# A change to a kernel

A Trainium2 kernel in raw Bass. Each change is traced through the code before it is run; then its result is given, and at the end why.

## The inputs

The reference program's inputs, by name, type and shape:

~~~text
L0_attn_x: float32 [16, 512, 128]
L0_attn_Wq: float32 [128, 128]
L0_attn_Wk: float32 [128, 128]
L0_attn_Wv: float32 [128, 128]
L0_attn_Wproj: float32 [128, 128]
L0_attn_lambda_q1: float32 [4]
L0_attn_lambda_k1: float32 [4]
L0_attn_lambda_q2: float32 [4]
L0_attn_lambda_k2: float32 [4]
L0_ffn_ln1_w: float32 [128]
L0_ffn_ln2_w: float32 [128]
L0_ffn_Wq: float32 [128, 128]
L0_ffn_Wk: float32 [128, 32]
L0_ffn_Wv: float32 [128, 32]
L0_ffn_Wo: float32 [128, 128]
L0_ffn_Wr: float32 [128, 8]
L0_ffn_Wg: float32 [8, 128, 256]
L0_ffn_Wu: float32 [8, 128, 256]
L0_ffn_Wd: float32 [8, 256, 128]
L1_attn_Wq: float32 [8, 128, 128]
L1_attn_bq: float32 [8, 128]
L1_attn_Wk: float32 [8, 128, 128]
L1_attn_bk: float32 [8, 128]
L1_attn_Wv: float32 [8, 128, 128]
L1_attn_bv: float32 [8, 128]
L1_attn_Wo: float32 [8, 128, 128]
L1_attn_bo: float32 [8, 128]
L1_attn_ln1_s: float32 [8, 128]
L1_attn_ln1_b: float32 [8, 128]
L1_attn_W1: float32 [8, 128, 512]
L1_attn_b1: float32 [8, 512]
L1_attn_W2: float32 [8, 512, 128]
L1_attn_b2: float32 [8, 128]
L1_attn_ln2_s: float32 [8, 128]
L1_attn_ln2_b: float32 [8, 128]
L1_ffn_fast_b: float32 [16, 16]
L1_ffn_w_fc: float32 [512, 128]
L1_ffn_w_proj: float32 [128, 512]
L1_ffn_u: float32 [512, 16]
L1_ffn_v: float32 [16, 128]
L1_ffn_gate: float32 []
~~~

## The kernel

This version passes the check below. Parts that the changes do not touch are left out, as marked.

~~~python
from contextlib import ExitStack
import concourse.bass as bass
from concourse import mybir
F32 = mybir.dt.float32
BF16 = mybir.dt.bfloat16
F32R = mybir.dt.float32r
ALU = mybir.AluOpType
ACT = mybir.ActivationFunctionType
AX = mybir.AxisListType
P = 128
SEQ = 512
NT = SEQ // P
# ... lines 13 to 18 left out
LN_EPS = 1e-5
OFF_DIAG = {0: (512, 384), 2: (896, 128), 1: (1024, 256)}
HEAD_COLS = 1280
E = 8
REGION = 16 * SEQ + SEQ
TILES = 39
SPARE = 7
# ... lines 26 to 37 stand in the diff
    RING = 5
    BUF = 3
# ... lines 40 to 47 left out
    with ExitStack() as ctx:
        def sb(name, shape, dt=F32):
            return ctx.enter_context(nc.sbuf_tensor("ga_" + name, shape, dt))
        def sem(name):
            own.append(nc.alloc_semaphore(name="ga_" + name))
            return own[-1]
# ... lines 54 to 59 left out
        xn = sb("xn", [P, NT, P])
# ... lines 61 to 77 left out
        mT = sb("mT", [48, SEQ], BF16)
        oT = sb("oT", [P, SEQ])
# ... lines 80 to 115 stand in the diff
        S = ctx.enter_context(nc.psum_tensor("ga_S", [P, 6, 512], F32))
        O = ctx.enter_context(nc.psum_tensor("ga_O", [P, 512], F32))
        M = ctx.enter_context(nc.psum_tensor("ga_M", [P, 512], F32))
# ... lines 119 to 126 left out
        xT_filled = sem("xT_filled")
# ... lines 128 to 165 left out
        clipped = sem("clipped")
        squared = sem("squared")
        row_ready = sem("row_ready")
        h_turned = sem("h_turned")
        h_copied = sem("h_copied")
        logits_filled = sem("logits_filled")
        logits_taken = sem("logits_taken")
        sel_ready = sem("sel_ready")
        ranks_filled = sem("ranks_filled")
        ranks_taken = sem("ranks_taken")
        slots_ready = sem("slots_ready")
        scattered = [sem("scattered0"), sem("scattered1")]
# ... lines 178 to 185 stand in the diff
            return 0 <= c < NB
        def score_banks(u):
# ... lines 188 to 192 left out
        def pe_program(pe):
# ... lines 194 to 265 left out
            def turn_h(r):
                bank_free()
                pe.wait_ge(row_ready, r + 1)
                for t in range(NT):
                    last = pe.transpose(M[:, t * P:(t + 1) * P], rows[:, r % 2, t, 0:P],
                                        C["ident"][:, :])
                last.then_inc(h_turned, 1)
                taken[0] = (h_copied, r + 1)
            def route(r):
                bank_free()
                for t in range(NT):
                    last = pe.matmul(M[:, t * E:(t + 1) * E], hT[:, t * P:(t + 1) * P], wr[:, :],
                                     start=(t == 0), stop=(t == NT - 1), skip_group_check=True)
                last.then_inc(logits_filled, 1)
                taken[0] = (logits_taken, r + 1)
            def rank(r):
                bank_free()
                pe.wait_ge(sel_ready, r + 1)
                pe.matmul(M[:, 0:NT * E], matsb[:, 0, :], sel[:, :, :], start=True, stop=False,
                          skip_group_check=True)
                for t in range(1, NT):
                    pe.matmul(M[:, t * E:NT * E], matsb[:, 1, :], sel[:, 0:NT - t, :], start=False,
                              stop=False, skip_group_check=True)
                for t in range(NT):
                    last = pe.matmul(M[:, NT * E:NT * E + E], matsb[:, 1, :], sel[:, t, :],
                                     start=False, stop=(t == NT - 1), skip_group_check=True)
                last.then_inc(ranks_filled, 1)
                taken[0] = (ranks_taken, r + 1)
# ... lines 294 to 372 left out
            project_q(1)
# ... lines 374 to 380 stand in the diff
                    m = 8 * b + s + 1 + AHEAD
# ... lines 382 to 439 left out
        def act_program(act):
# ... lines 441 to 473 left out
            def squares(p):
                act.wait_ge(clipped, p + 1)
                if p:
                    act.wait_ge(row_ready, p)
                for t in range(NT):
                    last = act.activation(junk[:, t, :], tile_of(H, p, t), ACT.Square,
                                          accum_out=ss[:, t:t + 1])
                last.then_inc(squared, 1)
            def copy_h(r):
                act.wait_ge(h_turned, r + 1)
                if r:
                    act.wait_ge(logits_filled, r)
                act.activation(hT[:, :], M[:, :], ACT.Copy).then_inc(h_copied, 1)
# ... lines 487 to 509 left out
            def ratios(r):
                act.wait_ge(gap_ready, r + 1)
                if r >= 2:
                    act.wait_ge(scattered[r % 2], 16 * 2 * NT * (r // 2))
# ... lines 514 to 520 stand in the diff
                    attending = 0 <= n < 8 * NB
# ... lines 522 to 545 left out
                    if s == 5 and exists(c3):
# ... lines 547 to 553 stand in the diff
                pool.wait_ge(stats_ready, c)
                pool.tensor_tensor(rstd[:, 0, :], mv[:, :, 1], C["ln_eps"][:, :], ALU.add)
                pool.drain()
                pool.tensor_tensor(rstd[:, 0, :], rstd[:, 0, :], C["half"][:, 0:NT], ALU.pow)
# ... lines 558 to 564 left out
                pool.tensor_tensor(rstd[:, 1, :], rstd[:, 1, :], C["half"][:, 0:NT], ALU.pow)
# ... lines 566 to 596 left out
            def clip(p):
                pool.wait_ge(sum_done, p + 1)
                h = H[:, 4 * p:4 * p + 4, :]
                pool.tensor_scalar(h, h, 100.0, -100.0, ALU.min, ALU.max).then_inc(clipped, 1)
            def make_rows(p):
                pool.wait_ge(squared, p + 1)
                pool.tensor_scalar(ss[:, :], ss[:, :], 1.0 / P, LN_EPS, ALU.mult, ALU.add)
                pool.drain()
                pool.tensor_tensor(ss[:, :], ss[:, :], C["half"][:, 0:NT], ALU.pow)
                pool.drain()
                if p >= 2:
                    pool.wait_ge(h_turned, p - 1)
                    pool.wait_ge(scattered[p % 2], 16 * 2 * NT * (p // 2))
                pool.tensor_scalar(rows[:, p % 2, :, P], token[:, :], float(SEQ * p), None, ALU.add)
                pool.tensor_tensor(rows[:, p % 2, :, 0:P], H[:, 4 * p:4 * p + 4, :],
                                   ss[:, :].unsqueeze(2).to_broadcast([P, NT, P]), ALU.mult
                                   ).then_inc(row_ready, 1)
            def weigh_rows(r):
                pool.wait_ge(ratio_ready, r + 1)
                pool.tensor_scalar(weight[:, :], ratio[:, r % 2, :], 1.0, None, ALU.add)
                pool.drain()
                pool.wait_ge(row_ready, r + 1)
                pool.tensor_tensor(rows[:, r % 2, :, P + 1], weight[:, :], minus_one[:, :], ALU.pow
                                   ).then_inc(weighted, 1)
            def scatter(r, j, tiles):
                done = 16 * 2 * NT * (r // 2)
                if j == 0:
# ... lines 624 to 631 stand in the diff
                                       float(NTOK), None, ALU.add)
                    pool.tensor_tensor(rows[:, r % 2, :, P + 1], rows[:, r % 2, :, P + 1],
                                       ratio[:, r % 2, :], ALU.mult)
                    pool.drain()
# ... lines 636 to 642 stand in the diff
            pool.memset(blank[:, 0:P], 0.0)
            pool.memset(blank[:, P:P + 1], 2.0 * NTOK)
            pool.memset(blank[:, P + 1:ROW], 0.0)
            pool.memset(minus_one[:, :], -1.0)
            pool.drain()
# ... lines 648 to 654 stand in the diff
                        rotate(c2)
# ... lines 656 to 658 left out
                    if s == 3 and 2 <= c3 < NB:
                        scales(c3)
# ... lines 661 to 676 stand in the diff
                    v.wait_ge(h_ready, c)
                for t in range(NT):
                    v.bn_stats(stats[:, t, :], tile_of(XT, c, t))
# ... lines 680 to 770 left out
            def choose(r):
# ... lines 772 to 792 left out
                v.tensor_tensor(sel[:, :, :], one[:, 0, :, :], one[:, 1, :, :], ALU.add
                                ).then_inc(sel_ready, 1)
            def place(r):
                v.wait_ge(ranks_filled, r + 1)
                v.tensor_tensor(pos[:, :, :], M[:, 0:NT * E].rearrange("p (t e) -> p t e", t=NT),
                                run[:, :].unsqueeze(1).to_broadcast([P, NT, E]), ALU.add)
                v.drain()
                v.tensor_tensor(run[:, :], run[:, :], M[:, NT * E:NT * E + E], ALU.add
                                ).then_inc(ranks_taken, 1)
                for j in range(2):
                    v.tensor_tensor(one[:, j, :, :], one[:, j, :, :], pos[:, :, :], ALU.mult)
                v.drain()
                v.tensor_reduce(slotf[:, :, :], one[:, :, :, :], AX.X, ALU.add)
                v.drain()
# ... lines 807 to 848 stand in the diff
                v.tensor_tensor(plan[:, 0, :], tile_no, plan[:, 0, :], ALU.subtract)
                v.drain()
                v.tensor_scalar(plan[:, 0, :], plan[:, 0, :], float(SEQ), None, ALU.mult)
                v.drain()
# ... lines 853 to 861 stand in the diff
            measure(1)
# ... lines 863 to 873 left out
            v.tensor_copy(run[:, :], first_row)
# ... lines 875 to 881 stand in the diff
                    scanning = 0 <= m < 8 * NB and b > -2
# ... lines 883 to 910 left out
                    if s == 1 and exists(r):
                        choose(r)
                    if s == 2 and 2 <= c3 < NB:
# ... lines 914 to 920 stand in the diff
                if c >= 3:
                    sp.wait_ge(q_loaded, 32 * (c - 2))
                sp.dma_start(stq[c % 2, :, 0:3, :], partsQ[:, 0:1, :].to_broadcast([P, 3, SEQ])
# ... lines 924 to 969 left out
            for k in range(SPARE):
                sp.dma_start(rows_of(xs, E * REGION + SEQ * k),
                             blank[:, :].unsqueeze(1).to_broadcast([P, NT, ROW])).then_inc(padded, 16)
            for b in range(-1, NB):
# ... lines 974 to 978 left out
                    load_k(c2)
# ... lines 980 to 992 stand in the diff
            block.scalar(act_program)
# ... lines 994 to 997 left out
def diff_attention(nc, C, XT, G, NB):
# ... lines 999 to 1007 left out
    with ExitStack() as ctx:
        def sb(name, shape, dt=F32):
            return ctx.enter_context(nc.sbuf_tensor("da_" + name, shape, dt))
        def sem(name):
            own.append(nc.alloc_semaphore(name="da_" + name))
            return own[-1]
# ... lines 1014 to 1022 left out
        xn = sb("xn", [P, NT, P])
# ... lines 1024 to 1061 left out
        xT_filled = sem("xT_filled")
# ... lines 1063 to 1108 left out
        Q, K = 0, 1
# ... lines 1110 to 1480 left out
                pool.tensor_tensor(rstd[:, :], rstd[:, :], C["half"][:, 0:NT], ALU.pow
                                   ).then_inc(rstd_ready, 1)
# ... lines 1483 to 1500 left out
                pool.tensor_tensor(rstd0, rstd0, C["half"][:, 0:NT], ALU.pow)
# ... lines 1502 to 1508 left out
                pool.tensor_tensor(both, both, C["half"][:, 0:NT], ALU.pow)
# ... lines 1510 to 1850 left out
def pairs_of_batches(eng, NB, step):
# ... lines 1852 to 1856 left out
    step(NB - 2, 0, False, False)
# ... lines 1858 to 1864 stand in the diff
    YR = 4
# ... lines 1866 to 1871 stand in the diff
            return ctx.enter_context(nc.sbuf_tensor("moe_" + name, shape, dt))
        def ps(name, shape, dt=F32):
            return ctx.enter_context(nc.psum_tensor("moe_" + name, shape, dt))
        def sem(name):
            own.append(nc.alloc_semaphore(name="moe_" + name))
            return own[-1]
# ... lines 1878 to 1886 left out
        weight = sb("weight", [P, YR, NT])
# ... lines 1888 to 1890 left out
        D = ps("D", [P, 2, 512])
        M = ps("M", [P, 512])
        T = ps("T", [P, 512])
# ... lines 1894 to 1918 left out
        wprT_filled = sem("wprT_filled")
# ... lines 1920 to 1925 stand in the diff
            def turn(j):
                pe.wait_ge(x_loaded[j % XR], 16 * (j // XR + 1))
# ... lines 1928 to 1950 left out
            def down(j):
# ... lines 1952 to 1954 left out
                for t in range(NT):
                    for f in range(FC):
                        last = pe.matmul(D[:, j % 2, t * P:(t + 1) * P],
                                         aT[:, j % 2, f, t * P:(t + 1) * P],
                                         w[:, j % XR, 2, f * P:(f + 1) * P],
# ... lines 1960 to 1967 stand in the diff
                if k == 3:
                    pe.wait_ge(fv_copied, 1)
                    for t in range(KC):
                        last = pe.matmul(T[:, t * P:(t + 1) * P], W["uT"][:, t * P:(t + 1) * P],
                                         W["fv"][:, :], start=(t == 0), stop=(t == KC - 1),
                                         skip_group_check=True)
# ... lines 1974 to 1988 left out
            for j in range(TILES):
                gate_up(j, 0)
                gate_up(j, 1)
                if j + 1 < TILES:
# ... lines 1993 to 1998 stand in the diff
            def silu(j, f):
# ... lines 2000 to 2009 left out
            def copy_w(j):
                act.wait_ge(w_loaded[j % XR], 16 * (j // XR + 1))
# ... lines 2012 to 2021 left out
            def ternary(k):
                if k == 2:
                    act.wait_ge(fv_filled, 1)
                    act.activation(W["fv"][:, :], T[0:16, 0:P], ACT.Copy).then_inc(fv_copied, 1)
                if k == 15:
                    act.wait_ge(wprT_filled, 1)
                    act.activation(W["wprT"][:, :, :], T[:, :].rearrange("p (k n) -> p k n", k=KC),
                                   ACT.Copy).then_inc(wprT_ready, 1)
                if k == 17:
# ... lines 2031 to 2036 stand in the diff
            for j in range(TILES):
                if j + 1 < TILES:
# ... lines 2039 to 2041 left out
                if j + 1 < TILES:
# ... lines 2043 to 2048 stand in the diff
                v.wait_ge(silu_ready, FC * j + f + 1)
# ... lines 2050 to 2060 left out
            def address(j):
                v.wait_ge(x_loaded[j % XR], 16 * (j // XR + 1))
# ... lines 2063 to 2081 left out
            def ternary(k):
# ... lines 2083 to 2139 left out
                if k == 18:
                    v.wait_ge(wfcT_high_ready, 1)
# ... lines 2142 to 2147 stand in the diff
            for j in range(TILES):
                if j + 1 < TILES:
# ... lines 2150 to 2155 left out
                if j:
# ... lines 2157 to 2165 stand in the diff
                for t in range(NT):
                    pool.indirect_dma_start(
# ... lines 2168 to 2173 stand in the diff
            def load_x(j):
                row = sp.value_load(R["plan"][0:1, 0, j:j + 1], min_val=0, max_val=LAST_ROW)
                sp.dma_start(x[:, j % XR, :, :], rows_of(R["xs"], row)).then_inc(x_loaded[j % XR], 16)
            def load_w(j):
                e = sp.value_load(R["plan"][0:1, 1, j:j + 1], min_val=0, max_val=E - 1)
                sp.dma_start(w[:, j % XR, :, :],
                             C["experts_dram"][ds(e, 1), :, :, :].rearrange("a p k f -> p (a k) f")
                             ).then_inc(w_loaded[j % XR], 16)
# ... lines 2182 to 2188 left out
            def store_parts(k):
                sp.wait_ge(low_ready, k + 1)
                sp.dma_start(R["split"][k], parts[:, k % 2, :, :, :].bitcast(F32)).then_inc(parts_stored[k % 2], 16)
# ... lines 2192 to 2194 left out
                    sp.dma_start(lnw[:, :], C["ln2w_dram"]).then_inc(lnw_loaded, 16)
                load_w(j)
# ... lines 2197 to 2209 stand in the diff
                        load_raw(block_at(j) + 2)
            for k in range(2):
                sp.wait_ge(parts_stored[k], 16 * ((NBLK + 1 - k) // 2))
# ... lines 2213 to 2220 left out
def collect(nc, C, XT, H, XC, R, NB):
    GR = 4
    own = []
    with ExitStack() as ctx:
        def sb(name, shape, dt=F32):
            return ctx.enter_context(nc.sbuf_tensor("tc_" + name, shape, dt))
        def sem(name):
            own.append(nc.alloc_semaphore(name="tc_" + name))
            return own[-1]
# ... lines 2230 to 2235 left out
        xn = sb("xn", [P, 2, NT, P])
        A = ctx.enter_context(nc.psum_tensor("tc_A", [P, 3, 512], F32))
# ... lines 2238 to 2240 left out
        clipped = sem("clipped")
# ... lines 2242 to 2296 left out
                pool.tensor_tensor(rstd[:, b % 2, :], rstd[:, b % 2, :], C["half"][:, 0:NT], ALU.pow)
# ... lines 2298 to 2342 left out
def ternary_weights(nc, ctx):
    def sb(name, shape, dt=F32):
        return ctx.enter_context(nc.sbuf_tensor("ff_" + name, shape, dt))
    W = {"wfc": sb("wfc", [P, 4, P]), "wpr": sb("wpr", [P, 512]), "uT": sb("uT", [16, 512]),
         "fbT": sb("fbT", [16, 16]), "vv": sb("vv", [16, P]), "gate": sb("gate", [P, 1]),
         "fv": sb("fv", [16, P]), "scl": sb("scl", [P, 5]), "rcp": sb("rcp", [P, 5]),
         "tfc": sb("tfc", [P, 4, P]), "tpr": sb("tpr", [P, 512]),
         "wfcT": sb("wfcT", [P, 2, 4, P], F32R), "wprT": sb("wprT", [P, 4, P]),
         "xT": sb("xT", [P, 2, 2, SEQ], F32R)}
# ... lines 2352 to 2359 left out
def ternary_stage(nc, C, XT, XC, W, NB):
# ... lines 2361 to 2364 left out
    with ExitStack() as ctx:
        def sb(name, shape, dt=F32):
            return ctx.enter_context(nc.sbuf_tensor("ff_" + name, shape, dt))
        def ps(name, shape, dt=F32):
            return ctx.enter_context(nc.psum_tensor("ff_" + name, shape, dt))
        def sem(name):
            return C["sems"].enter_context(nc.semaphore("ff_" + name))
# ... lines 2372 to 2375 left out
        xn = sb("xn", [P, 2, NT, P])
# ... lines 2377 to 2389 left out
        xT_filled = sem("xT_filled")
# ... lines 2391 to 2472 left out
                pool.tensor_tensor(rstd[:, c % 2, :], rstd[:, c % 2, :], C["half"][:, 0:NT],
                                   ALU.pow).then_inc(rstd_ready, 1)
# ... lines 2475 to 2555 left out
        def sb(name, shape, dt=F32):
            return ctx.enter_context(nc.sbuf_tensor("lb_" + name, shape, dt))
        def ps(name, shape, dt=F32):
            return ctx.enter_context(nc.psum_tensor("lb_" + name, shape, dt))
        def sem(name):
            return C["sems"].enter_context(nc.semaphore("lb_" + name))
# ... lines 2562 to 2581 left out
        xs = sb("xs", [P, 2, 2, SEQ], F32R)
# ... lines 2583 to 2598 left out
        K = ps("K", [P, 512])
        V = ps("V", [P, 512])
        H = ps("H", [P, 2, 512])
# ... lines 2602 to 2896 left out
                pool.tensor_tensor(out[:, :], out[:, :], C["half"][:, 0:NT], ALU.pow
                                   ).then_inc(done, 1)
# ... lines 2899 to 2946 left out
                pool.tensor_tensor(back_rstd[:, c, :], back_rstd[:, c, :], C["half"][:, 0:NT], ALU.pow
                                   ).then_inc(back_rstd_ready, 1)
# ... lines 2949 to 3089 left out
def layer_stack_kernel(nc, C):
    NB, NBLK = C["x_dram"].shape[0], C["bqkv_dram"].shape[0]
    NTILES = NB * NT
    with ExitStack() as sems, ExitStack() as ctx:
        def sb(name, shape, dt=F32):
            return ctx.enter_context(nc.sbuf_tensor(name, shape, dt))
        C = dict(C, sems=sems)
        XT = sb("XT", [P, NTILES, P])
        ident = sb("ident", [P, P])
        identb = sb("identb", [P, P], BF16)
        half = sb("half", [P, NT])
        G = {"wq": sb("g_wq", [P, 2, P]), "wk": sb("g_wk", [P, 64]), "wv": sb("g_wv", [P, 32]),
             "lnw": sb("g_lnw", [P, 1]), "rope": sb("g_rope", [P, 2, SEQ]),
             "k_rope": sb("g_k_rope", [64, SEQ]), "pair_sum": sb("g_pair_sum", [64, 32]),
             "ones": sb("g_ones", [3, SEQ], BF16), "q0": sb("g_q0", [P, 8, SEQ], BF16),
             "k0": sb("g_k0", [P, 4, SEQ], BF16), "v0": sb("g_v0", [P, NT, 4, 32]),
             "mv0": sb("g_mv0", [P, NT, 2]), "rstd0": sb("g_rstd0", [P, 2, NT]),
             "stq": nc.dram_tensor("ga_stq", (2, P, 6, SEQ), BF16, kind="Internal").ap(),
             "stk": nc.dram_tensor("ga_stk", (2, 32, 6, SEQ), BF16, kind="Internal").ap()}
        rms_eps = sb("rms_eps", [P, 1])
        ln_eps = sb("ln_eps", [P, NT])
        iota8 = sb("iota8", [P, 8])
        R = {"slot": sb("slot", [P, 2, 2, NT], mybir.dt.uint32),
             "plan": sb("plan", [P, 2, TILES], mybir.dt.int32),
             "pads": sb("pads", [P, E], mybir.dt.int32),
             "xs": nc.dram_tensor("moe_xs", (E * REGION + SPARE * SEQ, ROW), F32, kind="Internal").ap(),
             "ys": nc.dram_tensor("moe_ys", (2 * NTOK, P), F32, kind="Internal").ap(),
             "split": nc.dram_tensor("lb_split", (NBLK, P, 2, 7, P), F32, kind="Internal").ap()}
        C = dict(C, ident=ident, identb=identb, half=half, ln_eps=ln_eps, rms_eps=rms_eps, iota8=iota8)
        with ExitStack() as actx:
            half_masks = actx.enter_context(nc.sbuf_tensor("half_masks", [P, 2, 2, P], BF16))
# ... lines 3121 to 3129 stand in the diff
            ternary_stage(nc, C, XT, XC, W, NB)
def kernel(**inputs):
# ... lines 3132 to 3135 left out
    B, T, D = i["L0_attn_x"].shape
# ... lines 3137 to 3157 left out
        "iota8": np.tile(np.arange(8, dtype=f), (P, 1)),
# ... lines 3159 to 3195 left out
    C, feed = {"lambda_init": 0.8 - 0.6 * float(np.exp(-0.3))}, {}
# ... lines 3197 to 3205 left out
~~~

## The check

Each version is built for the chip and then run in the instruction-level simulator with its race detector on. The run must end, and the outputs must be finite and agree with the reference within bounds. A version can fail by a data race, a semaphore race, a deadlock, NaN or inf, wrong values, a read of memory that it has not written, or a refusal by the build. The simulator fills memory that was never written with NaN and refuses most reads of bytes that still belong to an earlier tile.

## Change 1, to the kernel above

~~~diff
--- before.py
+++ after.py
@@ -26,12 +26,13 @@
 LAST_ROW = E * REGION + (SPARE - 1) * SEQ
 ROUTE_VECS = 24 + TILES + E * E + 4
 ROW = P + 2
+WHOLE = 20
 NTOK = 16 * SEQ
 def ds(start, size):
     return bass.ds(start, size)
 def tile_of(T, b, t):
     return T[:, ds(NT * b + t, 1), :].rearrange("p a d -> p (a d)")
-def grouped_attention(nc, C, XT, H, G, R, NB):
+def grouped_attention(nc, C, XT, H, G, T, R, NB):
     VD = 8
     KV = 4
     KR = 6 * HD
@@ -80,36 +81,15 @@
         rsum = sb("rsum", [P, 4 * NT])
         y = sb("y", [P, NT, P])
         yT = sb("yT", [P, SEQ])
-        wr = sb("wr", [P, E])
         ln2w = sb("ln2w", [P, 1])
         mats = sb("mats", [P, 2, P])
-        matsb = sb("matsb", [P, 2, P], BF16)
-        vecs = sb("vecs", [P, ROUTE_VECS])
-        blank = sb("blank", [P, ROW])
-        token = sb("token", [P, NT])
-        ss = sb("ss", [P, NT])
-        junk = sb("junk", [P, NT, P])
-        rows = sb("rows", [P, 2, NT, ROW])
-        hT = sb("hT", [P, SEQ])
-        logit = sb("logit", [P, NT, E])
-        top = sb("top", [P, NT, 8])
-        topi = sb("topi", [P, NT, 8], mybir.dt.uint32)
-        topf = sb("topf", [P, 2, NT])
-        one = sb("one", [P, 2, NT, E])
-        sel = sb("sel", [P, NT, E], BF16)
-        run = sb("run", [P, E])
-        pos = sb("pos", [P, NT, E])
-        slotf = sb("slotf", [P, 2, NT])
-        gap = sb("gap", [P, 2, NT])
-        ratio = sb("ratio", [P, 2, NT])
-        weight = sb("weight", [P, NT])
-        minus_one = sb("minus_one", [P, NT])
-        count = sb("count", [P, 3, E])
-        flat = xn[:, :, :].rearrange("p t d -> p (t d)")
-        over = flat[:, 0:TILES * E].rearrange("p (k e) -> p k e", e=E)
-        plan = flat[:, TILES * E:TILES * E + 2 * TILES].rearrange("p (i k) -> p i k", i=2)
+        (wr, matsb, vecs, token, blank, ss, junk, rows, hT, logit, top, topi,
+         topf, one, sel, run, pos, slotf, gap, ratio, weight, minus_one, count) = (T[n] for n in (
+            "wr", "matsb", "vecs", "token", "blank", "ss", "junk", "rows", "hT", "logit",
+            "top", "topi", "topf", "one", "sel", "run", "pos", "slotf", "gap", "ratio", "weight", "minus_one", "count"))
+        over = T["over"]
         first_row, steps, tile_no, upto = (
-            vecs[:, 0:8], vecs[:, 8:24], vecs[:, 24:24 + TILES], vecs[:, 24 + TILES:88 + TILES])
+            vecs[:, 0:8], vecs[:, 8:24], vecs[:, 24:24 + WHOLE], vecs[:, 24 + TILES:88 + TILES])
         xs = R["xs"]
         stq, stk = G["stq"], G["stk"]
         stm = nc.dram_tensor("ga_stm", (2, 48, SEQ), BF16, kind="Internal").ap()
@@ -178,8 +158,6 @@
         gap_ready = sem("gap_ready")
         ratio_ready = sem("ratio_ready")
         weighted = sem("weighted")
-        pads_ready = sem("pads_ready")
-        second_rows = sem("second_rows")
         plan_ready = sem("plan_ready")
         padded = sem("padded")
         def exists(c):
@@ -374,7 +352,7 @@
             scan(3)
             project_qs(1)
             project_kk(1)
-            for b in range(-1, NB + 2):
+            for b in range(-1, NB + 1):
                 p, c, c2, c3, r = b - 1, b + 1, b + 2, b + 3, b - 2
                 for s in range(8):
                     n = 8 * b + s + 1
@@ -514,7 +492,7 @@
                 act.activation(ratio[:, r % 2, :], gap[:, r % 2, :], ACT.Exp).then_inc(ratio_ready, 1)
             act.preload_act_table_set("natural_log_exp_and_others")
             copy_xT(1)
-            for b in range(-1, NB + 2):
+            for b in range(-1, NB + 1):
                 p, c, c2, c3, r = b - 1, b + 1, b + 2, b + 3, b - 2
                 for s in range(8):
                     n = 8 * b + s + 1
@@ -547,7 +525,7 @@
                         copy_xT(c3)
                     if attending:
                         exponentials(n, 2)
-                    if s == 6 and exists(p):
+                    if s == 6 and 0 <= p < NB - 1:
                         squares(p)
         def pool_program(pool):
             def scales(c):
@@ -624,8 +602,6 @@
                     pool.wait_ge(weighted, r + 1)
                 if j == 0:
                     pool.wait_ge(slots_ready, r + 1)
-                elif r == NB - 1:
-                    pool.wait_ge(second_rows, 1)
                 elif tiles[0] == 0:
                     pool.wait_ge(scattered[r % 2], done + 16 * NT)
                     pool.tensor_scalar(rows[:, r % 2, :, P], rows[:, r % 2, :, P],
@@ -636,7 +612,7 @@
                 for t in tiles:
                     pool.indirect_dma_start(
                         xs[:, :], bass.IndirectOffsetOnAxis(ap=R["slot"][:, r % 2, j, t:t + 1], axis=0),
-                        rows[:, (r + j) % 2 if r == NB - 1 else r % 2, t, :], None
+                        rows[:, r % 2, t, :], None
                         ).then_inc(scattered[r % 2], 16)
             scales(1)
             pool.memset(v12[:, :, :, :, :], 0.0)
@@ -648,7 +624,7 @@
             pool.memset(v12[:, :, :, :, VD:VD + 1], 1.0).then_inc(zeroed, 1)
             first_residual()
             residual(1)
-            for b in range(-1, NB + 2):
+            for b in range(-1, NB + 1):
                 p, c2, c3, r = b - 1, b + 2, b + 3, b - 2
                 for s in range(8):
                     if s == 0 and exists(c2):
@@ -661,16 +637,16 @@
                         normalise(c3)
                     if s == 5 and 1 <= c3 < NB:
                         residual(c3)
-                    if s == 5 and exists(p):
+                    if s == 5 and 0 <= p < NB - 1:
                         clip(p)
-                    if s == (5 if p == NB - 1 else 6) and exists(p):
+                    if s == 6 and 0 <= p < NB - 1:
                         make_rows(p)
                     if s == 4 and exists(r):
                         weigh_rows(r)
-                    if s >= 4 and exists(r):
+                    if s >= 4 and 0 <= r < NB - 2:
                         scatter(r, s // 6, ((0, 1), (2, 3))[s % 2])
             for half in range(2):
-                pool.wait_ge(scattered[half], 16 * 2 * NT * (NB // 2))
+                pool.wait_ge(scattered[half], 16 * 2 * NT * (NB // 2 - 1))
         def dve_program(v):
             def measure(c):
                 if c > 1:
@@ -807,42 +783,38 @@
                 if r >= 2:
                     v.wait_ge(scattered[r % 2], 16 * 2 * NT * (r // 2))
                 v.tensor_copy(R["slot"][:, r % 2, :, :], slotf[:, :, :]).then_inc(slots_ready, 1)
-            def make_plan():
-                n, tiles, below = (count[:, k, :] for k in range(3))
-                last = (NB - 1) % 2
-                v.wait_ge(xT_filled, NB - 1)
-                v.drain()
-                v.tensor_copy(R["pads"][:, :], run[:, :]).then_inc(pads_ready, 1)
-                v.wait_ge(row_ready, NB)
-                v.wait_ge(h_turned, NB - 1)
-                v.wait_ge(scattered[1 - last], 16 * 2 * NT * (NB // 2))
-                v.tensor_scalar(rows[:, 1 - last, :, P], rows[:, last, :, P], float(NTOK), None, ALU.add)
-                v.tensor_copy(rows[:, 1 - last, :, 0:P], rows[:, last, :, 0:P])
-                v.wait_ge(weighted, NB)
-                v.tensor_tensor(rows[:, 1 - last, :, P + 1], rows[:, last, :, P + 1], ratio[:, last, :],
-                                ALU.mult)
-                v.drain()
-                v.sem_inc(second_rows, 1)
+            n, whole, below = (count[:, k, :] for k in range(3))
+            used, plan = T["used"], T["plan"]
+            def count_whole():
+                v.memset(used[:, E:E + 1], 0.0)
                 v.tensor_tensor(n, run[:, :], first_row, ALU.subtract)
+                v.drain()
+                v.tensor_scalar(n, n, float(-SEQ), None, ALU.add)
                 v.drain()
                 v.tensor_tensor(over[:, 0:16, :].rearrange("p k e -> p e k"),
                                 n.unsqueeze(2).to_broadcast([P, E, 16]),
-                                steps.unsqueeze(1).to_broadcast([P, E, 16]), ALU.is_gt)
-                v.drain()
-                v.tensor_reduce(tiles, over[:, 0:16, :].rearrange("p k e -> p e k"), AX.X, ALU.add)
-                v.drain()
-                v.tensor_tensor(over[:, 0:E, :], tiles.unsqueeze(1).to_broadcast([P, E, E]),
+                                steps.unsqueeze(1).to_broadcast([P, E, 16]), ALU.is_ge)
+                v.drain()
+                v.tensor_reduce(whole, over[:, 0:16, :].rearrange("p k e -> p e k"), AX.X, ALU.add)
+                v.drain()
+                v.tensor_tensor(over[:, 0:E, :], whole.unsqueeze(1).to_broadcast([P, E, E]),
                                 upto.rearrange("p (a e) -> p a e", a=E), ALU.mult)
                 v.drain()
                 v.tensor_reduce(below, over[:, 0:E, :], AX.X, ALU.add)
                 v.drain()
-                v.tensor_tensor(over[:, :, :], below.unsqueeze(1).to_broadcast([P, TILES, E]),
-                                tile_no.unsqueeze(2).to_broadcast([P, TILES, E]), ALU.is_le)
+                v.tensor_tensor(used[:, 0:E], whole, below, ALU.subtract)
+                v.drain()
+                v.tensor_scalar(used[:, 0:E], used[:, 0:E], float(WHOLE), 0.0, ALU.add, ALU.max)
+                v.drain()
+                v.tensor_tensor(used[:, 0:E], used[:, 0:E], whole, ALU.min)
+            def plan_whole():
+                v.tensor_tensor(over[:, :, :], below.unsqueeze(1).to_broadcast([P, WHOLE, E]),
+                                tile_no.unsqueeze(2).to_broadcast([P, WHOLE, E]), ALU.is_le)
                 v.drain()
                 v.tensor_reduce(plan[:, 1, :], over[:, :, :], AX.X, ALU.add)
                 v.drain()
                 v.tensor_tensor(over[:, :, :], over[:, :, :],
-                                tiles.unsqueeze(1).to_broadcast([P, TILES, E]), ALU.mult)
+                                whole.unsqueeze(1).to_broadcast([P, WHOLE, E]), ALU.mult)
                 v.drain()
                 v.tensor_reduce(plan[:, 0, :], over[:, :, :], AX.X, ALU.add)
                 v.drain()
@@ -853,9 +825,7 @@
                 v.scalar_tensor_tensor(out=plan[:, 0, :], in0=plan[:, 1, :], scalar=float(REGION),
                                        in1=plan[:, 0, :], op0=ALU.mult, op1=ALU.add)
                 v.drain()
-                v.tensor_scalar(plan[:, 1, :], plan[:, 1, :], float(E - 1), None, ALU.min)
-                v.drain()
-                v.tensor_copy(R["plan"][:, :, :], plan[:, :, :]).then_inc(plan_ready, 1)
+                v.tensor_copy(R["plan"][:, :, 0:WHOLE], plan[:, :, :]).then_inc(plan_ready, 1)
             def scan(m):
                 for part in range(3):
                     take_max(m, part)
@@ -875,7 +845,7 @@
             v.tensor_copy(token[:, :], vecs[:, 88 + TILES:92 + TILES])
             v.tensor_scalar(wr[:, :], wr[:, :], ln2w[:, 0:1], None, ALU.mult)
             v.tensor_copy(matsb[:, :, :], mats[:, :, :])
-            for b in range(-1, NB + 2):
+            for b in range(-1, NB + 1):
                 p, c, c2, c3, r = b - 1, b + 1, b + 2, b + 3, b - 2
                 for s in range(8):
                     m = 8 * b + s + 1 + AHEAD
@@ -914,7 +884,10 @@
                         measure(c3)
                     if s == 3 and exists(c):
                         shift(c)
-            make_plan()
+                    if s == 7 and b == NB - 1:
+                        count_whole()
+                    if s == 0 and b == NB:
+                        plan_whole()
         def sp_program(sp):
             def store_q(c):
                 sp.wait_ge(q_split, c)
@@ -980,13 +953,8 @@
                 if exists(c):
                     store_max(c)
                     load_max(c)
-            sp.wait_ge(pads_ready, 1)
-            for e in range(E):
-                row = sp.value_load(R["pads"][0:1, e:e + 1], min_val=0, max_val=E * REGION)
-                sp.dma_start(rows_of(xs, row), blank[:, :].unsqueeze(1).to_broadcast([P, NT, ROW])
-                             ).then_inc(padded, 16)
             sp.wait_ge(plan_ready, 1)
-            sp.wait_ge(padded, 16 * (SPARE + E))
+            sp.wait_ge(padded, 16 * SPARE)
         with nc.Block() as block:
             block.sync(sp_program)
             block.tensor(pe_program)
@@ -1858,7 +1826,7 @@
     step(NB - 1, 1, False, True)
 def rows_of(D, row):
     return D[ds(row, SEQ), :].rearrange("(t p) d -> p t d", p=P)
-def expert_tiles(nc, C, R, W, NBLK):
+def expert_tiles(nc, C, H, K, R, W, NBLK, NB):
     F = 256
     FC = F // P
     XR = 4
@@ -1866,6 +1834,9 @@
     KC = 4
     MAGIC = 1.5 * 2.0 ** 23
     FIRST = 18
+    REST = TILES - WHOLE
+    LAST = NB - 1
+    HELD = (NB - 2) % 2
     own = []
     with ExitStack() as ctx:
         def sb(name, shape, dt=F32):
@@ -1920,6 +1891,26 @@
         wprT_ready = sem("wprT_ready")
         wfcT_filled = sem("wfcT_filled")
         wfcT_high_ready = sem("wfcT_high_ready")
+        clipped = sem("clipped")
+        squared = sem("squared")
+        row_ready = sem("row_ready")
+        h_turned = sem("h_turned")
+        h_copied = sem("h_copied")
+        logits_filled = sem("logits_filled")
+        logits_taken = sem("logits_taken")
+        gap_ready = sem("gap_ready")
+        ratio_ready = sem("ratio_ready")
+        sel_ready = sem("sel_ready")
+        ranks_filled = sem("ranks_filled")
+        ranks_taken = sem("ranks_taken")
+        slots_ready = sem("slots_ready")
+        scattered = [sem("scattered0"), sem("scattered1")]
+        pads_ready = sem("pads_ready")
+        padded = sem("padded")
+        plan_ready = sem("plan_ready")
+        h_last = H[:, NT * LAST:NT * LAST + NT, :]
+        new, held = LAST % 2, HELD
+        rows, ratio, gap, slot = K["rows"], K["ratio"], K["gap"], R["slot"]
         def block_at(j):
             return (j - 3) // 2 if j >= 3 and j % 2 and (j - 3) // 2 < NBLK else None
         def pe_program(pe):
@@ -1960,8 +1951,35 @@
                                          start=(t == 0 and f == 0), stop=(f == FC - 1),
                                          skip_group_check=True)
                 last.then_inc(down_filled, 1)
+            def turn_h():
+                pe.wait_ge(row_ready, 1)
+                for t in range(NT):
+                    last = pe.transpose(T[:, t * P:(t + 1) * P], rows[:, new, t, 0:P],
+                                        C["ident"][:, :])
+                last.then_inc(h_turned, 1)
+            def route():
+                pe.wait_ge(h_copied, 1)
+                for t in range(NT):
+                    last = pe.matmul(T[:, t * E:(t + 1) * E], K["hT"][:, t * P:(t + 1) * P],
+                                     K["wr"][:, :], start=(t == 0), stop=(t == NT - 1),
+                                     skip_group_check=True)
+                last.then_inc(logits_filled, 1)
+            def rank():
+                before, ones, sel = K["matsb"][:, 0, :], K["matsb"][:, 1, :], K["sel"]
+                pe.wait_ge(logits_taken, 1)
+                pe.wait_ge(sel_ready, 1)
+                pe.matmul(T[:, 0:NT * E], before, sel[:, :, :], start=True, stop=False,
+                          skip_group_check=True)
+                for t in range(1, NT):
+                    pe.matmul(T[:, t * E:NT * E], ones, sel[:, 0:NT - t, :], start=False,
+                              stop=False, skip_group_check=True)
+                for t in range(NT):
+                    last = pe.matmul(T[:, NT * E:NT * E + E], ones, sel[:, t, :], start=False,
+                                     stop=(t == NT - 1), skip_group_check=True)
+                last.then_inc(ranks_filled, 1)
             def ternary(k):
                 if k == 1:
+                    pe.wait_ge(ranks_taken, 1)
                     pe.wait_ge(tern_loaded, 16 * 6)
                     pe.matmul(T[0:16, 0:P], W["fbT"][:, :], W["vv"][:, :], start=True, stop=True
                               ).then_inc(fv_filled, 1)
@@ -1993,6 +2011,12 @@
                     turn(j + 1)
                 if j:
                     down(j - 1)
+                if j == 0:
+                    turn_h()
+                if j == 1:
+                    route()
+                if j == 2:
+                    rank()
                 ternary(j - FIRST)
             down(TILES - 1)
         def act_program(act):
@@ -2031,6 +2055,19 @@
                     act.wait_ge(wfcT_filled, 1)
                     act.activation(W["wfcT"][:, 0, :, :], T[:, :].rearrange("p (k n) -> p k n", k=KC),
                                    ACT.Copy).then_inc(wfcT_high_ready, 1)
+            def squares():
+                act.wait_ge(clipped, 1)
+                for t in range(NT):
+                    last = act.activation(K["junk"][:, t, :], h_last[:, t, :], ACT.Square,
+                                          accum_out=K["ss"][:, t:t + 1])
+                last.then_inc(squared, 1)
+            def copy_h():
+                act.wait_ge(h_turned, 1)
+                act.activation(K["hT"][:, :], T[:, :], ACT.Copy).then_inc(h_copied, 1)
+            def ratios():
+                act.wait_ge(gap_ready, 1)
+                act.activation(ratio[:, new, :], gap[:, new, :], ACT.Exp).then_inc(ratio_ready, 1)
+            squares()
             copy_w(0)
             act.wait_ge(lnw_loaded, 16)
             copy_x(0)
@@ -2043,6 +2080,10 @@
                     copy_x(j + 1)
                 if block_at(j) is not None:
                     high_part(block_at(j))
+                if j == 0:
+                    copy_h()
+                if j == 2:
+                    ratios()
                 ternary(j - FIRST)
         def dve_program(v):
             def gated(j, f):
@@ -2142,6 +2183,94 @@
                     v.tensor_tensor(W["wfcT"][:, 1, :, :],
                                     T[:, :].rearrange("p (k n) -> p k n", k=KC),
                                     W["wfcT"][:, 0, :, :].bitcast(F32), ALU.subtract)
+            def choose():
+                logit, top, topi, topf, one = (K[n] for n in ("logit", "top", "topi", "topf", "one"))
+                v.wait_ge(logits_filled, 1)
+                v.tensor_copy(logit[:, :, :], T[:, 0:NT * E].rearrange("p (t e) -> p t e", t=NT)
+                              ).then_inc(logits_taken, 1)
+                v.drain()
+                for t in range(NT):
+                    v.max(top[:, t, :], logit[:, t, :])
+                v.drain()
+                for t in range(NT):
+                    v.max_index(topi[:, t, :], top[:, t, :], logit[:, t, :])
+                v.tensor_tensor(gap[:, new, :], top[:, :, 1], top[:, :, 0], ALU.subtract
+                                ).then_inc(gap_ready, 1)
+                v.drain()
+                v.tensor_copy(topf[:, :, :].rearrange("p j t -> p t j"), topi[:, :, 0:2])
+                v.drain()
+                v.tensor_tensor(one[:, :, :, :].rearrange("p j t e -> p (j t) e"),
+                                C["iota8"][:, :].unsqueeze(1).to_broadcast([P, 2 * NT, E]),
+                                topf[:, :, :].rearrange("p j t -> p (j t)").unsqueeze(2
+                                ).to_broadcast([P, 2 * NT, E]), ALU.is_equal)
+                v.drain()
+                v.tensor_tensor(K["sel"][:, :, :], one[:, 0, :, :], one[:, 1, :, :], ALU.add
+                                ).then_inc(sel_ready, 1)
+            def place():
+                pos, run, one, slotf = (K[n] for n in ("pos", "run", "one", "slotf"))
+                v.wait_ge(ranks_filled, 1)
+                v.tensor_tensor(pos[:, :, :], T[:, 0:NT * E].rearrange("p (t e) -> p t e", t=NT),
+                                run[:, :].unsqueeze(1).to_broadcast([P, NT, E]), ALU.add)
+                v.drain()
+                v.tensor_tensor(run[:, :], run[:, :], T[:, NT * E:NT * E + E], ALU.add
+                                ).then_inc(ranks_taken, 1)
+                for j in range(2):
+                    v.tensor_tensor(one[:, j, :, :], one[:, j, :, :], pos[:, :, :], ALU.mult)
+                v.drain()
+                v.tensor_reduce(slotf[:, :, :], one[:, :, :, :], AX.X, ALU.add)
+                v.drain()
+                v.tensor_copy(slot[:, new, :, :], slotf[:, :, :]).then_inc(slots_ready, 1)
+                v.tensor_copy(R["pads"][:, :], run[:, :]).then_inc(pads_ready, 1)
+            def plan_rest(k):
+                vecs, used, over, plan = (K[n] for n in ("vecs", "used", "over", "plan"))
+                n, tiles, below = (K["count"][:, i, :] for i in range(3))
+                first_row, steps, tile_no, upto = (
+                    vecs[:, 0:8], vecs[:, 8:24], vecs[:, 24:24 + REST], vecs[:, 24 + TILES:88 + TILES])
+                if k == 0:
+                    v.tensor_tensor(n, K["run"][:, :], first_row, ALU.subtract)
+                    v.drain()
+                    v.tensor_tensor(over[:, 0:16, :].rearrange("p k e -> p e k"),
+                                    n.unsqueeze(2).to_broadcast([P, E, 16]),
+                                    steps.unsqueeze(1).to_broadcast([P, E, 16]), ALU.is_gt)
+                if k == 1:
+                    v.drain()
+                    v.tensor_reduce(tiles, over[:, 0:16, :].rearrange("p k e -> p e k"), AX.X, ALU.add)
+                    v.drain()
+                    v.tensor_tensor(n, tiles, used[:, 0:E], ALU.subtract)
+                if k == 2:
+                    v.tensor_tensor(tiles, used[:, 1:E + 1], tiles, ALU.subtract)
+                    v.tensor_tensor(over[:, 0:E, :], n.unsqueeze(1).to_broadcast([P, E, E]),
+                                    upto.rearrange("p (a e) -> p a e", a=E), ALU.mult)
+                if k == 3:
+                    v.drain()
+                    v.tensor_reduce(below, over[:, 0:E, :], AX.X, ALU.add)
+                    v.drain()
+                    v.tensor_tensor(over[:, 0:REST, :], below.unsqueeze(1).to_broadcast([P, REST, E]),
+                                    tile_no.unsqueeze(2).to_broadcast([P, REST, E]), ALU.is_le)
+                if k == 4:
+                    v.drain()
+                    v.tensor_reduce(plan[:, 1, 0:REST], over[:, 0:REST, :], AX.X, ALU.add)
+                    v.tensor_tensor(over[:, 0:REST, :], over[:, 0:REST, :],
+                                    tiles.unsqueeze(1).to_broadcast([P, REST, E]), ALU.mult)
+                if k == 5:
+                    v.drain()
+                    v.tensor_reduce(plan[:, 0, 0:REST], over[:, 0:REST, :], AX.X, ALU.add)
+                    v.drain()
+                    v.tensor_tensor(plan[:, 0, 0:REST], tile_no, plan[:, 0, 0:REST], ALU.add)
+                if k == 6:
+                    v.drain()
+                    v.tensor_scalar(plan[:, 0, 0:REST], plan[:, 0, 0:REST], used[:, 0:1], float(SEQ),
+                                    ALU.add, ALU.mult)
+                    v.drain()
+                    v.scalar_tensor_tensor(out=plan[:, 0, 0:REST], in0=plan[:, 1, 0:REST],
+                                           scalar=float(REGION), in1=plan[:, 0, 0:REST],
+                                           op0=ALU.mult, op1=ALU.add)
+                if k == 7:
+                    v.drain()
+                    v.tensor_scalar(plan[:, 1, 0:REST], plan[:, 1, 0:REST], float(E - 1), None, ALU.min)
+                    v.drain()
+                    v.tensor_copy(R["plan"][:, :, WHOLE:TILES], plan[:, :, 0:REST]
+                                  ).then_inc(plan_ready, 1)
             rest_of_w(0)
             v.wait_ge(lnw_loaded, 16)
             rest_of_x(0)
@@ -2157,9 +2286,51 @@
                     take(j - 1)
                 if block_at(j) is not None:
                     low_part(block_at(j))
+                if j == 1:
+                    choose()
+                if j == 2:
+                    place()
+                plan_rest(j - 4)
                 ternary(j - FIRST)
             take(TILES - 1)
         def pool_program(pool):
+            def clip():
+                pool.tensor_scalar(h_last, h_last, 100.0, -100.0, ALU.min, ALU.max
+                                   ).then_inc(clipped, 1)
+            def make_rows():
+                ss = K["ss"]
+                pool.wait_ge(squared, 1)
+                pool.tensor_scalar(ss[:, :], ss[:, :], 1.0 / P, LN_EPS, ALU.mult, ALU.add)
+                pool.drain()
+                pool.tensor_tensor(ss[:, :], ss[:, :], C["half"][:, 0:NT], ALU.pow)
+                pool.drain()
+                pool.tensor_scalar(rows[:, new, :, P], K["token"][:, :], float(SEQ * LAST), None, ALU.add)
+                pool.tensor_tensor(rows[:, new, :, 0:P], h_last,
+                                   ss[:, :].unsqueeze(2).to_broadcast([P, NT, P]), ALU.mult
+                                   ).then_inc(row_ready, 1)
+            def weigh_rows():
+                weight = K["weight"]
+                pool.wait_ge(ratio_ready, 1)
+                pool.tensor_scalar(weight[:, :], ratio[:, new, :], 1.0, None, ALU.add)
+                pool.drain()
+                pool.tensor_tensor(rows[:, new, :, P + 1], weight[:, :], K["minus_one"][:, :], ALU.pow)
+                pool.drain()
+            def second_choice(i):
+                pool.wait_ge(scattered[i], 16 * NT)
+                pool.tensor_scalar(rows[:, i, :, P], rows[:, i, :, P], float(NTOK), None, ALU.add)
+                pool.tensor_tensor(rows[:, i, :, P + 1], rows[:, i, :, P + 1], ratio[:, i, :], ALU.mult)
+                pool.drain()
+            def scatter(i, choice):
+                for t in range(NT):
+                    pool.indirect_dma_start(
+                        R["xs"][:, :],
+                        bass.IndirectOffsetOnAxis(ap=slot[:, i, choice, t:t + 1], axis=0),
+                        rows[:, i, t, :], None).then_inc(scattered[i], 16)
+            clip()
+            scatter(held, 0)
+            make_rows()
+            second_choice(held)
+            scatter(held, 1)
             for j in range(TILES):
                 pool.wait_ge(dest_ready, j + 1)
                 pool.wait_ge(y_ready, j + 1)
@@ -2168,6 +2339,13 @@
                         R["ys"][:, :], bass.IndirectOffsetOnAxis(ap=dest[:, j % YR, t:t + 1], axis=0),
                         y[:, j % YR, t * P:(t + 1) * P], None, bounds_check=2 * NTOK - 1, oob_is_err=False
                         ).then_inc(y_stored[j % YR], 16)
+                if j == 2:
+                    weigh_rows()
+                    pool.wait_ge(slots_ready, 1)
+                    scatter(new, 0)
+                if j == 4:
+                    second_choice(new)
+                    scatter(new, 1)
             for k in range(YR):
                 pool.wait_ge(y_stored[k], 16 * NT * ((TILES + YR - 1 - k) // YR))
         def sp_program(sp):
@@ -2197,13 +2375,26 @@
             load_raw(0)
             load_raw(1)
             load_ternary_weights(sp, C, W, tern_loaded)
+            def pad(e):
+                if e == 0:
+                    sp.wait_ge(pads_ready, 1)
+                row = sp.value_load(R["pads"][0:1, e:e + 1], min_val=0, max_val=E * REGION)
+                sp.dma_start(rows_of(R["xs"], row),
+                             K["blank"][:, :].unsqueeze(1).to_broadcast([P, NT, ROW])).then_inc(padded, 16)
             for j in range(TILES):
+                if j + XR == WHOLE:
+                    sp.wait_ge(plan_ready, 1)
+                    sp.wait_ge(padded, 16 * E)
+                    for half in range(2):
+                        sp.wait_ge(scattered[half], 16 * 2 * NT)
                 if j + XR < TILES:
                     sp.wait_ge(x_turned, j + 1)
                     sp.wait_ge(dest_ready, j + 1)
                     load_x(j + XR)
                     sp.wait_ge(y_ready, j + 1)
                     load_w(j + XR)
+                if 0 <= j - 6 < E:
+                    pad(j - 6)
                 if block_at(j) is not None:
                     store_parts(block_at(j))
                     if block_at(j) + 2 < NBLK:
@@ -3121,9 +3312,24 @@
             A = dict(C, half_masks=half_masks)
             diff_attention(nc, A, XT, G, NB)
             H = actx.enter_context(nc.sbuf_tensor("H", [P, NTILES, P], F32))
-            grouped_attention(nc, A, XT, H, G, R, NB)
+            def held(name, shape, dt=F32):
+                return actx.enter_context(nc.sbuf_tensor(name, shape, dt))
+            T = {"wr": held("g_wr", [P, E]), "matsb": held("g_matsb", [P, 2, P], BF16),
+                     "vecs": held("g_vecs", [P, ROUTE_VECS]), "token": held("g_token", [P, NT]),
+                     "blank": held("g_blank", [P, ROW]), "ss": held("g_ss", [P, NT]),
+                     "junk": held("g_junk", [P, NT, P]), "rows": held("g_rows", [P, 2, NT, ROW]),
+                     "hT": held("g_hT", [P, SEQ]), "logit": held("g_logit", [P, NT, E]),
+                     "top": held("g_top", [P, NT, 8]), "topi": held("g_topi", [P, NT, 8], mybir.dt.uint32),
+                     "topf": held("g_topf", [P, 2, NT]), "one": held("g_one", [P, 2, NT, E]),
+                     "sel": held("g_sel", [P, NT, E], BF16), "run": held("g_run", [P, E]),
+                     "pos": held("g_pos", [P, NT, E]), "slotf": held("g_slotf", [P, 2, NT]),
+                     "gap": held("g_gap", [P, 2, NT]), "ratio": held("g_ratio", [P, 2, NT]),
+                     "weight": held("g_weight", [P, NT]), "minus_one": held("g_minus_one", [P, NT]),
+                     "count": held("g_count", [P, 3, E]), "used": held("g_used", [P, E + 1]),
+                     "over": held("g_over", [P, WHOLE, E]), "plan": held("g_plan", [P, 2, WHOLE])}
+            grouped_attention(nc, A, XT, H, G, T, R, NB)
             W = ternary_weights(nc, actx)
-            expert_tiles(nc, C, R, W, NBLK)
+            expert_tiles(nc, C, H, T, R, W, NBLK, NB)
             XC = H[:, :, :].rearrange("p (b t) d -> p b (t d)", t=NT)
             collect(nc, C, XT, H, XC, R, NB)
             linear_blocks(nc, C, R, XT, XC, W["xT"], NBLK, NB)
~~~

### Trace

1. The hunks, in order.
- `WHOLE = 20`; `grouped_attention` takes a dict `T`.
- Routing tiles (`rows`, `run`, `blank`, `count` and others) now come from `T`. `over` and `plan` leave the alias on `xn`, and `tile_no` becomes 20 wide.
- `pads_ready` and `second_rows` leave; four engine loops stop at b = NB instead of NB+1.
- ACT squares, Pool clip and `make_rows` stop at p = NB-2; scatter stops at r = NB-3; the final Pool wait becomes `NB // 2 - 1`.
- `make_plan` becomes `count_whole` (b = NB-1, s = 7) and `plan_whole` (b = NB, s = 0); SP drops the padding of experts.
- `expert_tiles` gains 17 semaphores and the last batch's routing in bank `T`, `plan_rest`, two scatters, pads and an SP gate at j = 16.
- The top level allocates the tiles in `actx`.

2. Sizes. `NTOK = 16 * SEQ`, so NB = 16. Routing in the first kernel covers r = 0..14, since b ends at 16 and r = b-2. Scatters cover r = 0..13, seven per parity, each 2*NT*16 = 128 increments. The wait `16 * 2 * NT * (NB // 2 - 1)` is 128*7 on each semaphore and is met exactly. Row set r = 14 stays in `rows[:, 0]` with `slot[:, 0]` and `ratio[:, 0]`, which matches `HELD = 14 % 2 = 0`; r = 15 uses index 1.

3. Does anything in the first kernel still wait for batch 15? `turn_h(r)` waits `row_ready` r+1, at most 15, and `make_rows` runs for p = 0..14, giving 15. `copy_h`, `choose` and `weigh_rows` are indexed by r. Some call sites are left out, but those printed use `exists(r)`. `second_rows` had its wait and its increment removed together, and `pads_ready` likewise. No orphan wait is printed.

4. Can 20 whole tiles always be found? `count_whole` follows routing of r = 13 (b = 15); the exact call of `place` is left out, but `scatter` at s >= 4 needs `slots_ready`, so it likely precedes s = 7. Rows so far: 14*512*2 = 14336 = 28 tiles' worth over 8 experts. The eight fractions sum to an integer below 8, so at least 21 tiles are whole. `n - SEQ >= steps` counts floors. With k at most 19, `plan[:, 1]` stays at most 7, so the removed clamp to E-1 is not needed.

5. `used[e] = min(max(whole - below + 20, 0), whole)`, with `below` inclusive, is the share of the first 20 tiles taken from expert e. `used[:, E]` is 0 by the memset. In `plan_rest`, `n = tiles - used`, and `tiles` becomes `used[e+1] - tiles[e]`. Summing that for e < e' gives used[e'] - used[0] minus the preceding remainders. Adding `tile_no` and `used[:, 0:1]` gives used[e'] + k - remainders, the right tile. For e' = 8, used[8] = 0, so the row falls in the spare area. At most 39 - 32 = 7 spare tiles are needed, and SPARE is 7. `over[:, 0:REST]` with REST = 19 fits 20 rows; the operand shapes agree.

6. Are reads of `xs` clear of late writes? Tiles 0..19 contain only rows of batches 0..13, whose scatters were waited for. Held and new scatters land at ranks past those rows. Pads begin at the final `run`, past all real rows. At j = 16, `j + XR == WHOLE` makes SP wait `plan_ready` 1, `padded` 128 and both `scattered` at 128 before reading plan[20]. `plan_rest` writes only columns 20..38, disjoint from the loads of columns 0..19. Is overlap judged by address? The passing version let spare-row padding and Pool scatters run with no printed order between them, which fits that reading. Closed by addresses.

7. Deadlock at the start. ACT `squares()` waits `clipped`, Pool's first instruction. Pool then scatters held and `make_rows` waits `squared`. PE j = 0 does `gate_up(0)`, `turn(1)`, then `turn_h` on `row_ready`; ACT `copy_h` follows `copy_x(1)`, which needs `turn(1)`, already issued. PE j = 1 issues `down(0)` before `route`; DVE does `take(0)` before `choose`. PE j = 2 `rank` needs `sel_ready` from DVE j = 1; DVE j = 2 `place` needs `rank`. Pool j = 2 waits `y_ready` 3, from `take(2)` at DVE j = 3, past `place`; `ratio_ready` comes from ACT j = 2. No cycle.

8. Later gates. Pool j = 4 `second_choice(new)` waits 64, supplied by four scatters at j = 2. SP `pad` at j = 6..13 needs `pads_ready` from DVE j = 2. At j = 16, the plan comes from DVE j = 11 and the scatters from Pool j = 4. None depends on a load of tile 20. All gates open.

9. Bank `T`. `turn_h` writes, `copy_h` reads, `route` waits `h_copied`. `choose` reads, `rank` waits `logits_taken` and `sel_ready`. `place` reads twice with a drain between, then increments `ranks_taken`, which ternary k = 1 (j = 19) awaits. The 512 columns that `copy_h` reads are all written by four transposes. `turn`'s bank is left out; the printed ternary use of `T` has no wait on `turn`. The first matmul of `route` and of `rank` has `start`, as the Trainium skill's PSUM page requires for an accumulation group.

10. Reuse of `rows`. `second_choice(held)` waits 64 on `scattered[0]` after four DMAs, so the payload is read before it is altered; a drain precedes the next scatter. `make_rows` writes `rows[:, 1]`, last read by r = 13's scatters, already waited for. `weigh_rows` drains before `scatter(new, 0)`, and `slots_ready` covers the index.

11. DVE ordering. `plan_rest(1)` ends with `n = tiles - used`, with no drain; `plan_rest(2)` starts without one and reads `n`. Is that an unordered read? The two calls are one trip apart, with gated, address and take of the next trip between them. Their bodies are left out, so a drain there cannot be confirmed. The Vector engine page of the Trainium skill says that a same-engine read after write without a semaphore can be stale, and that one intervening op removes the observed staleness. Many intervene, so values hold; whether the detector is satisfied rests on unseen lines. The other steps drain first or read drained values.

12. Cross-block handover. `weigh_rows(14)`, the `slots_ready` of `place(14)` and batch 15's sum now have no waiter inside their block, leaving the block end to order them; its code is not printed.

13. Space. The held tiles are about 12 KB per partition (`rows` 4160 bytes, `junk` and `hT` 2048 each), alive through `linear_blocks`. The total cannot be formed. Names do not collide with printed ones: `g_wr` against `g_wq`, `g_wk`, `g_wv`.

14. Weighing. No certain fault appears. The riskiest new access is the early load of whole tiles while scatters continue, closed by the floor count and the j = 16 gate. Remaining risks are the missing drain in `plan_rest(2)` (a data race), the block handover and space. The forecast is a pass.

Verdict before the run: it passes the check (chance of passing: 73 in 100).

### Result

The version failed with a data race.

~~~text
RaceCondition: Single-core race (core 0)
READ(g_count) without proper synchronization with prior op WRITE(g_count) which is DVE instruction #1953, but this READ is only synchronized with DVE instructions through #1952.
Prior Instruction I-26244 : DVE TensorTensor out=[dt.float32@g_count_set:[[24, 128], [1, 8]]] in=[dt.float32@g_count_set+8:[[24, 128], [1, 8]], dt.float32@g_used_set:[[9, 128], [1, 8]]] op=AluOpType.subtract 
Current Instruction I-26263 : DVE TensorTensor out=[dt.float32@g_over_set:[[160, 128], [1, 64]]] in=[dt.float32@g_count_set:[[24, 128], [0, 8], [1, 8]], dt.float32@g_vecs_set+63:[[131, 128], [1, 64]]] op=AluOpType.mult 
~~~

## Trying a fix

Step 11 found this: DVE #1953, I-26244, is `n = tiles - used` closing `plan_rest(1)`, and I-26263 is the `upto` product in `plan_rest(2)` reading `n`, synchronised only through #1952. The intervening ops did not order it; the repair owes a drain before k == 2 reads.

~~~diff
--- before.py
+++ after.py
@@ -2239,4 +2239,5 @@
                     v.tensor_tensor(n, tiles, used[:, 0:E], ALU.subtract)
                 if k == 2:
+                    v.drain()
                     v.tensor_tensor(tiles, used[:, 1:E + 1], tiles, ALU.subtract)
                     v.tensor_tensor(over[:, 0:E, :], n.unsqueeze(1).to_broadcast([P, E, E]),
~~~

The drain finishes the write of `n` before either op of `plan_rest(2)`. The other printed steps k = 1 and k = 3 to 7 drain before they read what the previous step wrote. No count, wait or byte of space changes. The remaining risk is a second fault: the in-place write of `over` right after its reduction in k == 4, left-out uses of bank `T`, or the `xs` loads and the plan gate at j = 16. The printed orders support a pass. Chance of passing: 84 in 100.

The patched version failed with a data race.

~~~text
RaceCondition: Single-core race (core 0)
WRITE(g_over) without proper synchronization with prior op READ(g_over) which is DVE instruction #1980, but this WRITE is only synchronized with DVE instructions through #1979.
Prior Instruction I-26306 : DVE TensorReduce out=[dt.float32@g_plan_set+20:[[40, 128], [1, 19]]] in=[dt.float32@g_over_set:[[160, 128], [8, 19], [1, 8]]] op=AluOpType.add axis=AxisListType.X 
Current Instruction I-26307 : DVE TensorTensor out=[dt.float32@g_over_set:[[160, 128], [1, 152]]] in=[dt.float32@g_over_set:[[160, 128], [1, 152]], dt.float32@g_count_set+8:[[24, 128], [0, 19], [1, 8]]] op=AluOpType.mult 
~~~

### A second try, on top of the first

The first fault is gone: the new message lies two steps further on, and shows another one that it hid. In `plan_rest(4)` the reduction I-26306, DVE #1980, reads `over[:, 0:REST, :]` as 19 rows of 8 into `plan[:, 1, 0:REST]`. The next op, I-26307, writes the product with `tiles` over the same 152 elements of `g_over`, and is synchronised only through #1979, by the drain that opens the step. So a later write is not ordered after the earlier read. The change split `plan_whole`'s sequence, where a drain stands between the same two ops, and left that drain out. The repair owes it back between them. Every other rewrite of `over`, `n`, `tiles` and `plan` in `plan_rest` now follows a drain after its last read by another op.

~~~diff
--- before.py
+++ after.py
@@ -2252,4 +2252,5 @@
                     v.drain()
                     v.tensor_reduce(plan[:, 1, 0:REST], over[:, 0:REST, :], AX.X, ALU.add)
+                    v.drain()
                     v.tensor_tensor(over[:, 0:REST, :], over[:, 0:REST, :],
                                     tiles.unsqueeze(1).to_broadcast([P, REST, E]), ALU.mult)
~~~

The added drain makes the reduction finish reading `over` before the product overwrites it, as in `plan_whole`. The values and semaphore counts stay the same. In k == 5 to 7 each dependent pair has a drain between its ops. Still unproved are the gate at j = 16, the `xs` loads behind it, and the ternary use of bank `T` from j = 19; the addresses and waits traced for them hold, so a pass is likely. Chance of passing: 86 in 100.

The patched version passed the check.

The last run confirms that the two drains together cure both races and keep the whole change; the patched version was not run on a chip. The second drain was run only on top of the first.

Try 2 says "The change split `plan_whole`'s sequence". The sequence split was that of the old `make_plan`, which also had a drain there; `plan_whole` is new in the change.

## Why change 1 failed

The rule that decides the first fault is that a same-engine read after a write needs synchronisation; it is in the message and on the Trainium skill's VectorE page. The old `make_plan` had a drain between producing `tiles` and multiplying it.

The second message gives the other rule: a write over bytes that an earlier op of the same engine reads can need order too, as it does between these two instructions. The old `make_plan` drained between its reduction of `over` and the in-place product. The PSUM page says that drain waits for the engine to go idle, so one drain serves either case.

On a chip (not run), harm is unlikely. The `tiles` subtract in `k == 2` stands between the pair, and the VectorE page measured that one intervening op removes the staleness. It does not promise this for these shapes.

The trace in hindsight. Step 11 reached the exact place of the first fault, then took comfort from the page's measured staleness ("Many intervene, so values hold") and left the detector to "unseen lines"; step 14 kept the race only as a remaining risk. The check includes a race detector, and intervening ops are not a synchronisation.

Step 11's "The other steps drain first or read drained values" holds for reads after writes, but it looked at no write after a read. It so passed over `k == 4`, where a reduce reads `over` and the next line overwrites it; the second run failed there.

Step 1 miscounts: `expert_tiles` gains 18 semaphores under 17 names, since `scattered` holds two.

Of step 14's other risks, the block handover and space did not stop the patched version.

To carry over. When a drained Vector sequence is split into parts called on successive trips, check each part's first reads against the last write of the part before, and each overwrite against the last read of the same bytes, inside a part as well; require a drain or semaphore between them, since ops in between are no synchronisation to the race detector.
